# A change to a kernel

A Trainium2 kernel in raw Bass. Each change is traced through the code before it is run; then its result is given, and at the end why.

## The inputs

From the reference program:

~~~python
kernel_name = 'mk_gnn_resnorm_d4_gnn_r16_d8a6ab'
~~~

The reference program's inputs, by name, type and shape:

~~~text
x: float32 [6250, 128]
src: int32 [206250]
dst: int32 [206250]
edge_attr_50: float32 [206250, 50]
edge_type_16: int32 [206250]
edge_weight: float32 [206250]
node_type_8: int32 [6250]
L0_gnn_W: float32 [128, 128]
L0_gnn_att_src: float32 [4, 32]
L0_gnn_att_dst: float32 [4, 32]
L0_gnn_gat_bias: float32 [128]
L0_gnn_skip_W: float32 [128, 128]
L0_gnn_skip_b: float32 [128]
L0_gnn_ln_g: float32 [128]
L0_gnn_ln_b: float32 [128]
L1_gnn_Wlin: float32 [128, 128]
L1_gnn_blin: float32 [128]
L1_gnn_gamma: float32 [128]
L1_gnn_beta: float32 [128]
L1_gnn_Wg: float32 [128, 128]
L1_gnn_bg: float32 [128]
L2_gnn_type_emb: float32 [8, 128]
L2_gnn_Wk: float32 [256, 128]
L2_gnn_Wq: float32 [256, 128]
L2_gnn_Wv: float32 [256, 128]
L2_gnn_rel_scale: float32 [16, 8]
L2_gnn_Wo: float32 [128, 128]
L2_gnn_bo: float32 [128]
L2_gnn_Wskip: float32 [256, 128]
L2_gnn_gamma: float32 [128]
L2_gnn_beta: float32 [128]
L3_gnn_mlp_w1: float32 [128, 50]
L3_gnn_mlp_b1: float32 [128]
L3_gnn_mlp_w2: float32 [128, 128]
L3_gnn_mlp_b2: float32 [128]
L3_gnn_lin1_w: float32 [128, 128]
L3_gnn_lin2_w: float32 [128, 128]
L3_gnn_lin2_b: float32 [128]
L3_gnn_lin_w: float32 [128, 128]
L3_gnn_lin_b: float32 [128]
~~~

## The kernel

This version passes the check below. Parts that the changes do not touch are left out, as marked.

~~~python
from contextlib import ExitStack
import numpy as np
import concourse.bass as bass
from concourse import mybir
F32 = mybir.dt.float32
BF16 = mybir.dt.bfloat16
I32 = mybir.dt.int32
U32 = mybir.dt.uint32
ALU = mybir.AluOpType
ACT = mybir.ActivationFunctionType
AX = mybir.AxisListType
P = 128
N = 6250
E = 206250
KT = 4
SLOTS = 4
ROUND = KT * SLOTS
NR = -(-E // (P * ROUND))
T = NR * ROUND
EP = T * P
CT = 10
PARTS = 2
PT = CT // PARTS
PN = PT * P
QN = PN // 2
CN = CT * P
NC = -(-(N + P) // CN)
NP = NC * CN
NT = NP // P
# ... lines 30 to 32 left out
H0, C0 = 4, 32
H2, C2 = 8, 16
ROW0 = P + 2 * H0
TP = -(-T // P)
Z0 = 2 * H0 + 1
QR = ROUND * H0
# ... lines 39 to 44 stand in the diff
SP_CAP = 20.0
TW = 6470
class Steps:
    def __init__(self, engine, sem, base=0):
        self.engine, self.sem, self.base, self.n = engine, sem, base, 0
    def mark(self, ins):
        ins.then_inc(self.sem, 1)
        self.n += 1
    def settle(self):
        self.engine.wait_ge(self.sem, self.base + self.n)
    def link(self, ins):
        self.mark(ins)
        self.settle()
class Arena:
    def __init__(self, tensor, lo, hi):
        self.t, self.at, self.hi = tensor, lo, hi
    def take(self, *dims, parts=P, dtype=F32):
        n = int(np.prod(dims))
        words = n if dtype in (F32, I32, U32) else -(-n // 2)
        v = self.t[0:parts, self.at:self.at + words]
        self.at += words
        assert self.at <= self.hi, (self.at, self.hi)
        if dtype != F32:
            v = v.bitcast(dtype)
# ... lines 69 to 72 left out
def over(ap, *shape):
    while len(ap.shape) < len(shape):
        ap = ap.unsqueeze(len(ap.shape))
    return ap.to_broadcast(list(shape))
def build(nc, a, out):
    ctx = ExitStack()
    with ctx:
# ... lines 80 to 82 left out
        def sem(name):
            layer_sems.append(nc.alloc_semaphore(name=name))
            return layer_sems[-1]
        passed = {e: nc.alloc_semaphore(name=f"passed_{e}") for e in ("sync", "gpsimd", "scalar", "vector", "tensor")}
        def met(engine):
            name = {nc.sync: "sync", nc.gpsimd: "gpsimd", nc.scalar: "scalar", nc.vector: "vector", nc.tensor: "tensor"}[engine]
            engine.sem_inc(passed[name], 1)
# ... lines 90 to 93 left out
        def sems(name, n=SLOTS):
            return [sem(f"{name}{b}") for b in range(n)]
# ... lines 96 to 100 left out
        kv_d = scratch("hgt_kv_table", (NP, 2 * P))
        q_d = scratch("hgt_q_table", (NP, P))
# ... lines 103 to 106 left out
        xT = sb("xT", [P, NP])
        xn = sb("xn", [P, NT, P])
        AC = sb("AC", [P, T * 2 * H0])
        PM = sb("PM", [P, T * H2])
        TMP = sb("TMP", [P, TW])
# ... lines 112 to 115 left out
        iota_p = sb("iota_p", [P, 1])
        ident = sb("ident", [P, P])
# ... lines 118 to 120 left out
        dinv = sb("dinv", [P, NT])
        degs = sb("degs", [P, 3, NT])
        deg, dgc, dgw = degs[:, 0, :], degs[:, 1, :], degs[:, 2, :]
        WA = sb("WA", [P, 3 * P])
        WB = sb("WB", [P, 5 * P])
        rows = sb("rows", [P, 3 * P])
        cols = sb("cols", [P, 16])
        typ = sb("typ", [P, 5 * P])
# ... lines 129 to 133 left out
        PS = [ctx.enter_context(nc.psum_tensor(f"ps{i}", [P, 2, 512], F32)) for i in range(4)]
        def psv(i, *dims, parts=P):
            v = PS[i][0:parts, :, :].rearrange("p a b -> p (a b)")
            n = int(np.prod(dims))
            names = "abcd"[:len(dims)]
            v = v[:, 0:n]
            return v if len(dims) == 1 else v.rearrange(
                f"p ({' '.join(names)}) -> p {' '.join(names)}", **dict(zip(names, dims)))
# ... lines 142 to 144 left out
        acc1 = AC[:, 0:NP]
        hkeep = AC[:, NP:2 * NP].rearrange("p (t f) -> p t f", f=P)
        def table_rows(d, c, width):
            return d[bass.ds(c * CN, CN), 0:width].rearrange("(t p) f -> p t f", p=P)
# ... lines 149 to 156 left out
        c0, v0, w_ready, rows_ready, brk_done, mm, evac, st0 = (sem("start_consts"), sem("start_dve"), sem("start_w_ready"), sem("start_rows_ready"),
            sem("start_breaks"), sem("start_h"), sem("start_h_copied"), sem("start_stores"))
        A = Arena(TMP, 0, TW)
# ... lines 160 to 180 left out
        A = Arena(AC, 0, T * 2 * H0)
# ... lines 182 to 190 left out
        with nc.Block() as block:
            @block.sync
            def _(sp):
# ... lines 194 to 203 left out
                lo = 0
                for hi in STORED:
# ... lines 206 to 208 left out
                    lo = hi
# ... lines 210 to 254 left out
            def _(pe):
                pe.wait_ge(w_ready, 1)
                for n in range(GROUPS):
                    for t in group_tiles(n):
                        if t % CT == 0:
                            pe.wait_ge(ld_x[t // CT], 16)
                        if t == n * GROUP and n >= 8:
                            pe.wait_ge(evac, n - 7)
                        m = nc.tensor.matmul(group_bank(n)[:, t % GROUP * ROW0:(t % GROUP + 1) * ROW0], xT[:, t * P:(t + 1) * P], W_ext, start=True, stop=True)
                    m.then_inc(mm, 1)
# ... lines 265 to 327 left out
        def newton(dve, s, r, v, w):
            s.link(dve.tensor_tensor(w, r, r, ALU.mult))
            s.link(dve.tensor_tensor(w, w, v, ALU.mult))
            s.link(dve.tensor_scalar(w, w, -0.5, 1.5, ALU.mult, ALU.add))
            s.link(dve.tensor_tensor(r, r, w, ALU.mult))
        def rstd_act(act, ln_done, vr, rs, var_ready, rstd_ready, count, extra=0):
            act.wait_ge(var_ready, count + 1)
            nc.scalar.activation(rs, vr, ACT.Ln).then_inc(ln_done, 1)
            act.wait_ge(ln_done, count + 1 + extra)
            nc.scalar.activation(rs, rs, ACT.Exp, scale=-0.5).then_inc(rstd_ready, 1)
# ... lines 338 to 380 left out
        A = Arena(PM, T, T * H2)
# ... lines 382 to 388 left out
        A = Arena(TMP, 0, TW)
# ... lines 390 to 428 left out
        with nc.Block() as block:
# ... lines 430 to 482 left out
            def _(pe):
                pe.sem_inc(agg, AHEAD)
                pe.sem_inc(ad_mm, 2)
                def program(narrow):
# ... lines 487 to 502 left out
                    def sums(i, b, par):
# ... lines 504 to 509 left out
                        for k in range(KT):
                            o, row_ = oh[:, b, k, :], g[:, par, b * KT + k, :]
                            bank, c, start, stop = sum_place(narrow, b, k)
# ... lines 513 to 586 left out
            def _(dve):
# ... lines 588 to 601 left out
                def program(narrow):
                    def add_half(i, h):
                        at = acc2[:, :, bass.ds(first_node(dve, i * ROUND), P)]
# ... lines 605 to 611 left out
                    def rescale_first(i):
                        at = acc2[:, :, bass.ds(first_node(dve, i * ROUND), P)]
# ... lines 614 to 688 left out
        ld, staged, mm, read, used, fs, acts, vrdy, rrdy, lnd, xt, xc = (sem("gat_end_loads"), sem("gat_end_staged"), sem("gat_end_products"),
            sem("gat_end_read"), sem("gat_end_used"), sem("gat_end_dve"), sem("gat_end_exp"), sem("gat_end_var"), sem("gat_end_rstd"),
            sem("gat_end_ln"), sem("gat_end_x_t"), sem("gat_end_x_copied"))
        A = Arena(PM, 0, T * H2)
        rb = A.take(4, P)
        bsum = A.take(P)
        xs = A.take(CN)
        ac = A.take(CN)
# ... lines 697 to 701 left out
        sm, vr, rs = A.take(CT), A.take(CT), A.take(CT)
        def residual_out(dve, s, t, q, sm, vr, rs, vrdy, rrdy, c, per, j, xnew):
            s.link(dve.tensor_tensor(t, t, xn[:, bass.ds(c * CT, CT), :], ALU.add))
            layer_norm(dve, s, t, q, sm, vr, rs, vrdy, rrdy, c * per + j)
            met(dve)
            s.link(dve.tensor_copy(xn[:, bass.ds(c * CT, CT), :], t))
        def part(j):
            return slice(j * PT, (j + 1) * PT)
        def transpose_x(pe, t, banks, xt):
            for j in range(PARTS):
                for k in range(PT):
                    m = nc.tensor.transpose(psv(banks[j], PT, P)[:, k, :], t[:, j * PT + k, :], ident[:, :])
                m.then_inc(xt, 1)
        def keep_x(act, c, banks, xt, xc):
            for j in range(PARTS):
                act.wait_ge(xt, PARTS * c + j + 1)
                met(act)
                nc.scalar.copy(xT[:, bass.ds(c * CN + j * PN, PN)], psv(banks[j], PN)).then_inc(xc, 1)
        with nc.Block() as block:
            @block.sync
            def _(sp):
                for j, n_ in enumerate(("L0_gnn_gat_bias", "L0_gnn_skip_b", "L0_gnn_ln_g", "L0_gnn_ln_b")):
                    sp.dma_start(rb[:, j, :], row_bc(n_)).then_inc(ld, 16)
                sp.wait_ge(ld, 64)
# ... lines 726 to 770 left out
            def _(dve):
# ... lines 772 to 774 left out
                per = 60
                with dve.Fori(0, NC) as c:
# ... lines 777 to 790 left out
                    for j in range(PARTS):
                        tj = t[:, part(j), :]
                        dve.wait_ge(mm, 7 * c + 3 + 3 * j)
                        if j == 0:
                            dve.wait_ge(xc, PARTS * (c + 1))
# ... lines 796 to 809 left out
                    dve.sem_inc(fs, per - s.n)
                    dve.sem_inc(used, 1)
        layer_ends()
        ld, staged, mm, lin, bs, bact, used, stored, row_free = (sem("gcn_loads"), sem("gcn_staged"), sem("gcn_products"), sem("gcn_linear"),
            sem("gcn_dve"), sem("gcn_act"), sem("gcn_used"), sem("gcn_stored"), sem("gcn_row_free"))
        A = Arena(TMP, 0, TW)
        ys = A.take(CN)
        hrow = A.take(CT, P)
        A = Arena(PM, 0, T * H2)
        x1 = A.take(NP)
        sq = A.take(N)
        with nc.Block() as block:
            @block.sync
            def _(sp):
                for j, n_ in enumerate(("L1_gnn_Wlin_T", "L1_gnn_Wg_T")):
                    sp.dma_start(WA[:, j * P:(j + 1) * P], a[n_]).then_inc(ld, 16)
                for j, n_ in enumerate(("L1_gnn_blin", "L1_gnn_gamma", "L1_gnn_beta")):
                    sp.dma_start(cols[:, j:j + 1], col_in(n_)).then_inc(ld, 16)
                sp.sem_inc(row_free, 1)
                with sp.Fori(0, NC) as c:
                    sp.wait_ge(used, c + 2)
                    met(sp)
                    sp.dma_start(table_rows(tab1_d, c, P), hrow).then_inc(stored, 16)
                    sp.wait_ge(stored, 16 * (c + 1))
                    sp.sem_inc(row_free, 1)
            @block.tensor
            def _(pe):
                pe.wait_ge(ld, 80)
                with pe.Fori(0, NC) as c:
                    for j in range(PARTS):
                        pe.wait_ge(lin, PARTS * c + j + 1)
# ... lines 841 to 843 left out
                with pe.Fori(0, NC) as c:
                    pe.wait_ge(staged, c + 1)
                    pe.wait_ge(used, c + 1)
# ... lines 847 to 850 left out
            def _(act):
                act.sem_inc(lin, PARTS)
                act.wait_ge(ld, 80)
                with act.Fori(0, NC) as c:
                    for j in range(PARTS):
                        act.wait_ge(mm, PARTS * c + j + 1)
                        met(act)
                        nc.scalar.activation(x1[:, bass.ds(c * CN + j * PN, PN)].rearrange("p (a b) -> p a b", a=2), PS[j][:, :, 0:QN],
                                             ACT.Identity, bias=cols[:, 0:1]).then_inc(lin, 1)
                act.wait_ge(bs, 3)
                nc.scalar.activation(sq, x1[:, 0:N], ACT.Square, accum_out=cols[:, 4:5]).then_inc(bact, 1)
                act.wait_ge(bs, 5)
                nc.scalar.activation(cols[:, 6:7], cols[:, 5:6], ACT.Ln).then_inc(bact, 1)
                nc.scalar.activation(dinv[:, :], deg, ACT.Ln).then_inc(bact, 1)
                act.wait_ge(bact, 3)
                nc.scalar.activation(cols[:, 6:7], cols[:, 6:7], ACT.Exp, scale=-0.5).then_inc(bact, 1)
                nc.scalar.activation(dinv[:, :], dinv[:, :], ACT.Exp, scale=-0.5).then_inc(bact, 1)
                act.wait_ge(bs, 16)
                with act.Fori(0, NC) as c:
                    act.wait_ge(mm, PARTS * NC + c)
                    met(act)
                    nc.scalar.copy(ys, x1[:, bass.ds(c * CN, CN)]).then_inc(staged, 1)
            @block.vector
            def _(dve):
                s = Steps(dve, bs)
                dve.wait_ge(lin, PARTS * (NC + 1))
                s.link(dve.tensor_reduce(cols[:, 3:4], x1[:, 0:N], AX.X, ALU.add))
                s.link(dve.tensor_scalar(cols[:, 3:4], cols[:, 3:4], -1.0 / N, None, ALU.mult))
                s.link(dve.tensor_scalar(x1, x1, cols[:, 3:4], None, ALU.add))
                dve.wait_ge(bact, 1)
                s.link(dve.tensor_scalar(cols[:, 5:6], cols[:, 4:5], 1.0 / N, BN_EPS, ALU.mult, ALU.add))
                s.link(dve.tensor_copy(dgc, deg))
                dve.wait_ge(bact, 5)
                newton(dve, s, cols[:, 6:7], cols[:, 5:6], cols[:, 7:8])
                newton(dve, s, dinv[:, :], dgc, dgw)
                s.link(dve.tensor_tensor(cols[:, 6:7], cols[:, 6:7], cols[:, 1:2], ALU.mult))
                s.link(dve.tensor_scalar(x1, x1, cols[:, 6:7], cols[:, 2:3], ALU.mult, ALU.add))
                s.link(dve.scalar_tensor_tensor(x1, x1, 0.01, x1, ALU.mult, ALU.max))
                assert s.n == 16
                dve.sem_inc(used, 1)
                with dve.Fori(0, NC) as c:
                    s = Steps(dve, bs, PARTS * c + 16)
                    dve.wait_ge(mm, PARTS * NC + c + 1)
                    dve.wait_ge(row_free, c + 1)
                    for j in range(PARTS):
                        s.link(dve.tensor_tensor(hrow[:, part(j), :], psv(2 + j, PT, P), over(dinv[:, bass.ds(c * CT + j * PT, PT)], P, PT, P), ALU.mult))
                    met(dve)
                    dve.tensor_copy(hkeep[:, bass.ds(c * CT, CT), :], hrow).then_inc(used, 1)
        idx_ready, gath, oh_done, agg, acc_step = sems("gcn_idx"), sems("gcn_gathered"), sem("gcn_onehot"), sem("gcn_sums"), sem("gcn_added")
        ty_ready, ty_done, rel_mm, rel_kept, rel_stored = (sems("gcn_edge_types", 2), sem("gcn_type_onehot"), sem("gcn_rel_product"), sem("gcn_rel_kept"),
                                                           sems("gcn_rel_stored", 2))
        A = Arena(TMP, 0, TW)
        idx = A.take(SLOTS, KT, dtype=U32)
        g = A.take(SLOTS, KT, P)
# ... lines 905 to 910 stand in the diff
        rel_ps = [PS[2][:, j, 0:KT * H2].rearrange("p (k h) -> p k h", h=H2) for j in range(2)]
        with nc.Block() as block:
            @block.sync
            def _(sp):
                def load_idx(i, b):
                    sp.dma_start(idx[:, b, :], a["src_et"][:, bass.ds((i * SLOTS + b) * KT, KT)]).then_inc(idx_ready[b], 16)
                def load_types(i, h):
                    sp.dma_start(types[:, 2 * h:2 * h + 2, :].rearrange("p b e -> p (b e)"),
                                 a["rel_row"][0, bass.ds((i * 2 + h) * HALF * P, HALF * P)].partition_broadcast(NREL)).then_inc(ty_ready[h], 16)
                for b in range(SLOTS):
# ... lines 921 to 926 stand in the diff
                        met(sp)
                        load_idx(i + 1, b)
                        if b % 2:
                            sp.wait_ge(ty_done, i * SLOTS + b + 1)
                            met(sp)
                            load_types(i + 1, b // 2)
            @block.gpsimd
            def _(pool):
                with pool.Fori(0, NR) as i:
                    for b in range(SLOTS):
                        pool.wait_ge(idx_ready[b], 16 * (i + 1))
                        pool.wait_ge(agg, i * SLOTS + b + 1)
                        met(pool)
                        for k in range(KT):
                            pool.indirect_dma_start(
                                out=g[:, b, k, :], out_offset=None, in_=tab1_d,
                                in_offset=bass.IndirectOffsetOnAxis(ap=idx[:, b, k:k + 1], axis=0)).then_inc(gath[b], 16)
# ... lines 944 to 949 stand in the diff
                            n = i * SLOTS + b
                            pe.wait_ge(ty_done, n + 1)
                            pe.wait_ge(rel_kept, n + 1)
                            for k in range(KT):
                                m = nc.tensor.matmul(rel_ps[b % 2][:, k, :], oh16[:, b % 2, k * P:(k + 1) * P], rel, start=True, stop=True)
# ... lines 955 to 958 left out
                            for k in range(KT):
                                bank, c, start, stop = sum_place(narrow, b, k)
                                m = nc.tensor.matmul(PS[bank][:, 0, c:c + P], g[:, b, k, :], oh[:, b % 2, k, :], start=start, stop=stop)
# ... lines 962 to 964 left out
            def _(act):
                act.sem_inc(rel_kept, 2)
                def round_(j, i, par, last):
                    act.wait_ge(rel_stored[par], 16 * j + 16)
                    for b in range(SLOTS):
                        act.wait_ge(rel_mm, i * SLOTS + b + 2)
                        met(act)
                        nc.scalar.copy(relw[:, par, b * KT:(b + 1) * KT, :], rel_ps[b % 2]).then_inc(rel_kept, 1)
                    act.wait_ge(rel_kept, i * SLOTS + SLOTS + 2)
                    met(act)
                    act.dma_start(rel_d[:, bass.ds(i * ROUND * H2, ROUND * H2)], relw[:, par, :, :].rearrange("p t h -> p (t h)")).then_inc(rel_stored[par], 16)
                act.dma_start(rel_d[:, T * H2:(T + ROUND) * H2], ones[:, 0:ROUND * H2]).then_inc(rel_stored[1], 16)
# ... lines 977 to 981 left out
            def _(dve):
                def prepare(n, b):
                    dve.wait_ge(agg, n + 3)
                    dve.tensor_tensor(oh[:, b % 2, :, :], iota_ps.unsqueeze(1).to_broadcast([P, KT, P]),
                                      over(lr[:, bass.ds(n * KT, KT)], P, KT, P), ALU.is_equal).then_inc(oh_done, 1)
                def edge_types(i, b, n):
                    dve.wait_ge(ty_ready[b // 2], 16 * (i + 1))
                    dve.wait_ge(rel_mm, n + 1)
                    dve.tensor_tensor(oh16[:, b % 2, :], types[:, b, :], iota_pp[0:NREL, :].to_broadcast([NREL, KT * P]), ALU.is_equal).then_inc(ty_done, 1)
                def program(narrow):
                    def round_(i, last):
                        for b in range(SLOTS):
# ... lines 994 to 1000 left out
                            accumulate(dve, acc_step, agg, SLOTS, i, b, narrow, lambda first: AC[:, bass.ds(first, P)],
                                       lambda bank, c: PS[bank][:, 0, c:c + P])
                    dve.wait_ge(ty_ready[0], 16)
                    dve.tensor_tensor(oh16[:, 0, :], types[:, 0, :], iota_pp[0:NREL, :].to_broadcast([NREL, KT * P]), ALU.is_equal).then_inc(ty_done, 1)
                    prepare(0, 0)
# ... lines 1006 to 1158 stand in the diff
                                                              sem("hgt_scored"))
        q_mm, top_mm, top, weighed, node_copied, turned, rescaled = (sem("hgt_q_product"), sem("hgt_top_product"), sem("hgt_top"), sem("hgt_weights"),
                                                                     sem("hgt_by_node"), sem("hgt_turned"), sem("hgt_wide_rescaled"))
        padded, ref_kept = sem("hgt_padded"), sem("hgt_reference_kept")
        A = Arena(PM, 0, T * H2)
        g = A.take(2, ROUND, KVW)
        oh = A.take(SLOTS, KT, P)
        lrb = A.take(SLOTS, KT * P)
        A = Arena(TMP, 0, TW)
        idx = A.take(2, ROUND, dtype=U32)
# ... lines 1169 to 1172 left out
        relw = A.take(2, ROUND, H2)
        dot = A.take(ROUND, H2)
        sc = A.take(ROUND, H2)
        best = A.take(1)
        fac = A.take(1)
        best_row = A.take(1, parts=1)
        pair = A.take(2, 2, parts=1)
        q_ps = [PS[0][:, j, :].rearrange("p (k f) -> p k f", f=P) for j in range(2)]
        sums_ps = PS[1][:, 0, 0:P + H2]
        wts = PS[1][:, 1, 0:ROUND * H2].rearrange("p (t h) -> p t h", h=H2)
# ... lines 1183 to 1186 left out
        with nc.Block() as block:
            @block.sync
            def _(sp):
                def load_idx(i, par):
                    sp.dma_start(idx[:, par, :], a["src_et"][:, bass.ds(i * ROUND, ROUND)]).then_inc(idx_ready[par], 16)
                def load_rel(i, par):
                    sp.dma_start(relw[:, par, :, :].rearrange(flat_q), rel_d[:, bass.ds(i * ROUND * H2, ROUND * H2)]).then_inc(rel_ready[par], 16)
                def program(narrow):
                    def load_rows(i, h):
                        sp.dma_start(lrb[:, 2 * h:2 * h + 2, :].rearrange("p b e -> p (b e)"),
                                     lrow_d[0, bass.ds((i * 2 + h) * HALF * P, HALF * P)].partition_broadcast(P)).then_inc(lr_ready[h], 16)
# ... lines 1198 to 1237 left out
            def _(pe):
                pe.sem_inc(agg, AHEAD)
                def program(narrow):
# ... lines 1241 to 1249 left out
                    def sums(i, b, par):
# ... lines 1251 to 1318 left out
            def _(dve):
# ... lines 1320 to 1343 left out
                def program(narrow):
                    def add_half(i, h):
                        at = acc2[:, :, bass.ds(first_node(dve, i * ROUND), P)]
# ... lines 1347 to 1349 left out
                        part_ = PS[2][:, h, 0:2 * P].rearrange("p (a n) -> p a n", a=2)
# ... lines 1351 to 1357 left out
                    def wide_sums(i, par):
                        at = acc2[:, :, bass.ds(first_node(dve, i * ROUND), P)]
# ... lines 1360 to 1445 left out
        ld, tld, staged, mm, used, fs, acts, vrdy, rrdy, lnd, xt, xc = (sem("hgt_end_loads"), sem("hgt_end_types"), sem("hgt_end_staged"),
            sem("hgt_end_products"), sem("hgt_end_used"), sem("hgt_end_dve"), sem("hgt_end_exp"), sem("hgt_end_var"), sem("hgt_end_rstd"),
            sem("hgt_end_ln"), sem("hgt_end_x_t"), sem("hgt_end_x_copied"))
        A = Arena(PM, 0, T * H2)
        rb = A.take(3, P)
        xs = A.take(CN)
        ac = A.take(CN)
# ... lines 1453 to 1458 left out
        nt8 = A.take(CN, parts=NTYPE, dtype=I32)
        oh8 = A.take(CN, parts=NTYPE)
        sm, vr, rs = A.take(CT), A.take(CT), A.take(CT)
        with nc.Block() as block:
            @block.sync
            def _(sp):
                for j, n_ in enumerate(("L2_gnn_bo", "L2_gnn_gamma", "L2_gnn_beta")):
                    sp.dma_start(rb[:, j, :], row_bc(n_)).then_inc(ld, 16)
                with sp.Fori(0, NC) as c:
                    sp.dma_start(nt8, a["type_row"][0, bass.ds(c * CN, CN)].partition_broadcast(NTYPE)).then_inc(tld, 16)
                    sp.wait_ge(used, c + 1)
                    met(sp)
                sp.wait_ge(ld, 48)
# ... lines 1472 to 1489 left out
            def _(pe):
                pe.sem_inc(mm, 1)
                with pe.Fori(0, NC) as c:
# ... lines 1493 to 1498 left out
                    for k in range(CT):
                        w = slice(k * P, (k + 1) * P)
                        ps = psv(2 + k // PT, PT, P)[:, k % PT, :]
# ... lines 1502 to 1508 left out
            def _(dve):
# ... lines 1510 to 1519 left out
                per = 60
# ... lines 1521 to 1549 left out
        ld, cd, ca, bt = sem("sch_loads"), sem("sch_dve"), sem("sch_sin"), sem("sch_bias")
        A = Arena(PM, 0, T * H2)
# ... lines 1552 to 1561 left out
        with nc.Block() as block:
            @block.sync
            def _(sp):
                for dst_, src_ in ((lin1, a["L3_gnn_lin1_w_T"]), (w1, a["L3_gnn_mlp_w1_T"]), (w2, a["L3_gnn_mlp_w2_T"]), (lin2, a["L3_gnn_lin2_w_T"]),
                                   (linw, a["L3_gnn_lin_w_T"]), (cw, a["w_et"]), (b1, col_in("L3_gnn_mlp_b1")), (l2b, col_in("L3_gnn_lin2_b")),
                                   (brow, a["L3_gnn_mlp_b2"].rearrange("(o f) -> o f", o=1))):
                    sp.dma_start(dst_, src_).then_inc(ld, 16)
                sp.wait_ge(ld, 144)
            @block.tensor
            def _(pe):
                pe.wait_ge(ld, 144)
                nc.tensor.matmul(PS[0][0:1, 0, 0:P], ones[:, 0:1], w2, start=True, stop=True).then_inc(bt, 1)
            @block.vector
            def _(dve):
# ... lines 1576 to 1593 left out
                for j in range(3):
                    part = bsplit[32 * j:32 * j + 1, :].rearrange("p (k f) -> p k f", f=P)
# ... lines 1596 to 1599 left out
            def _(act):
                act.wait_ge(cd, 7)
                nc.scalar.activation(wq, wq, ACT.Sin).then_inc(ca, 1)
        staged, mm, evac, stored, row_free = sem("sch_staged"), sem("sch_products"), sem("sch_copied"), sem("sch_stored"), sem("sch_row_free")
        A = Arena(TMP, 0, TW)
        xs = A.take(CN)
# ... lines 1606 to 1608 left out
            def _(sp):
                sp.sem_inc(row_free, 1)
                with sp.Fori(0, NC) as c:
                    sp.wait_ge(evac, PARTS * (c + 1))
                    met(sp)
                    sp.dma_start(table_rows(tab3_d, c, P), hrow).then_inc(stored, 16)
                    sp.wait_ge(stored, 16 * (c + 1))
                    sp.sem_inc(row_free, 1)
            @block.scalar
            def _(act):
                with act.Fori(0, NC) as c:
                    act.wait_ge(mm, c + 1)
                    met(act)
                    nc.scalar.copy(xs, xT[:, bass.ds(c * CN, CN)]).then_inc(staged, 1)
                    act.wait_ge(mm, c + 2)
                    act.wait_ge(row_free, c + 1)
                    for j in range(PARTS):
                        nc.scalar.copy(hrow[:, part(j), :], psv(j, PT, P)).then_inc(evac, 1)
            @block.tensor
            def _(pe):
                pe.sem_inc(mm, 1)
                with pe.Fori(0, NC) as c:
                    pe.wait_ge(staged, c + 1)
                    for k in range(CT):
                        m = nc.tensor.matmul(psv(k // PT, PT, P)[:, k % PT, :], xs[:, k * P:(k + 1) * P], lin1, start=True, stop=True)
                    m.then_inc(mm, 1)
# ... lines 1635 to 1637 left out
        A = Arena(PM, after_cw, T * H2)
# ... lines 1639 to 1643 left out
        A = Arena(TMP, 0, TW)
# ... lines 1645 to 1650 left out
        with nc.Block() as block:
# ... lines 1652 to 1669 left out
            def _(pool):
                with pool.Fori(0, NR) as i:
                    for b in range(SLOTS):
                        pool.wait_ge(idx_ready[b], 16 * (i + 1))
                        pool.wait_ge(msg_done, i * SLOTS + b + 1)
                        met(pool)
                        for k in range(KT):
                            pool.indirect_dma_start(
                                out=g[:, b, k, :], out_offset=None, in_=tab3_d,
                                in_offset=bass.IndirectOffsetOnAxis(ap=idx[:, b, k:k + 1], axis=0)).then_inc(gath[b], 16)
            @block.tensor
            def _(pe):
# ... lines 1682 to 1685 left out
                def filters_out(b, n):
# ... lines 1687 to 1689 left out
                    for k in range(KT):
                        m = nc.tensor.matmul(wb[b % 2][:, k, :], soft[:, b % 2, k * P:(k + 1) * P], w2, start=False, stop=(k == KT - 1),
                                             skip_group_check=True)
                    m.then_inc(w_mm, 1)
                def sums(i, b, n, narrow):
# ... lines 1695 to 1697 left out
                    for k in range(KT):
                        bank, c, start, stop = sum_place(narrow, b, k)
# ... lines 1700 to 1730 left out
            def _(dve):
# ... lines 1732 to 1735 left out
                def messages(i, b, n):
# ... lines 1737 to 1740 left out
                    for k in range(KT):
                        t_ = bass.ds(n * KT + k, 1)
# ... lines 1743 to 1766 left out
        ld, mm, used, fs, acts, vrdy, rrdy, lnd, z_act, st = (sem("sch_end_loads"), sem("sch_end_products"), sem("sch_end_used"), sem("sch_end_dve"),
            sem("sch_end_soft"), sem("sch_end_var"), sem("sch_end_rstd"), sem("sch_end_ln"), sem("sch_end_log"), sem("sch_end_stored"))
        A = Arena(TMP, 0, TW)
# ... lines 1770 to 1773 left out
        sm, vr, rs = A.take(CT), A.take(CT), A.take(CT)
        lb = A.take(P)
        with nc.Block() as block:
            @block.sync
            def _(sp):
                sp.dma_start(lb, row_bc("L3_gnn_lin_b")).then_inc(ld, 16)
                with sp.Fori(0, NC) as c:
                    sp.wait_ge(used, c + 1)
                    met(sp)
                    sp.dma_start(table_rows(out, c, P), xn[:, bass.ds(c * CT, CT), :]).then_inc(st, 16)
                sp.wait_ge(st, 16 * NC)
# ... lines 1785 to 1797 left out
            def _(act):
                with act.Fori(0, NC) as c:
                    s = Steps(act, z_act, 4 * c)
                    act.wait_ge(mm, 2 * c + 1)
                    for j in range(PARTS):
                        s.link(nc.scalar.activation(e_[:, j, :, :], PS[j][:, :, 0:QN], ACT.Relu, bias=cap2, scale=-1.0))
                    s.link(nc.scalar.activation(e_, e_, ACT.Exp, bias=capc, scale=-1.0))
                    s.link(nc.scalar.activation(e_, e_, ACT.Ln, bias=1.0))
                    rstd_act(act, lnd, vr, rs, vrdy, rrdy, c)
            @block.vector
            def _(dve):
                dve.wait_ge(ld, 16)
                dve.sem_inc(acts, 1)
                per = 40
# ... lines 1812 to 1834 left out
    def edges(v, fill, shift=0):
# ... lines 1836 to 1872 left out
~~~

## The check

Each version is built for the chip and then run in the instruction-level simulator with its race detector on. The run must end, and the outputs must be finite and agree with the reference within bounds. A version can fail by a data race, a semaphore race, a deadlock, NaN or inf, wrong values, a read of memory that it has not written, or a refusal by the build. The simulator fills memory that was never written with NaN and refuses most reads of bytes that still belong to an earlier tile.

## Change 1, to the kernel above

~~~diff
--- before.py
+++ after.py
@@ -39,6 +39,7 @@
 GW = P + Z0
 KVW = 2 * P + H2
 NTYPE, NREL, NG = 8, 16, 50
+TY = 64 + NTYPE
 BIG = 1e30
 LN_EPS, BN_EPS, SM_EPS = 1e-5, 1e-5, 1e-16
 LN2 = float(np.log(2.0))
@@ -905,6 +906,13 @@
         oh = A.take(2, KT, P)
         A = Arena(PM, 0, T * H2)
         types = A.take(SLOTS, KT * P, parts=NREL, dtype=I32)
+        hp_ld, hp_mm, hp = sem("hgt_prep_loads"), sem("hgt_prep_type"), sem("hgt_prep_dve")
+        emb_T, T8s = cols[:, 0:NTYPE], rows[0:NTYPE, 0:P]
+        T8b = WA[0:TY, 0:3 * P // 2].bitcast(BF16)
+        tyrow = PM[0:TY, 3328:3328 + NP].bitcast(I32)
+        oh8b = PM[0:TY, 3328 + NP:3328 + NP + NP // 2].bitcast(BF16)
+        t8, t8b = TMP[0:NTYPE, 4000:4000 + 3 * P], TMP[0:NTYPE, 4000 + 3 * P:4000 + 6 * P]
+        type_of = cols[0:TY, NTYPE:NTYPE + 1]
         oh16 = A.take(2, KT * P, parts=NREL)
         relw = A.take(2, ROUND, H2)
         iota_ps, iota_pp = PS[3][:, 1, 0:P], PS[3][:, 1, P:P + 1]
@@ -921,6 +929,14 @@
                     load_idx(0, b)
                 for h in range(2):
                     load_types(0, h)
+                for j, n_ in enumerate(("L2_gnn_Wk", "L2_gnn_Wv", "L2_gnn_Wq", "L2_gnn_Wskip")):
+                    sp.dma_start(WB[:, j * P:(j + 1) * P], a[n_][0:P, :]).then_inc(hp_ld, 16)
+                    sp.dma_start(typ[:, j * P:(j + 1) * P], a[n_][P:2 * P, :]).then_inc(hp_ld, 16)
+                sp.dma_start(WB[:, 4 * P:5 * P], a["L2_gnn_Wo"]).then_inc(hp_ld, 16)
+                sp.dma_start(emb_T, a["L2_gnn_type_emb_T"]).then_inc(hp_ld, 16)
+                sp.wait_ge(hp, 4)
+                for j in range(3):
+                    sp.dma_start(tyrow[32 * j:32 * j + NTYPE, :], a["type_row"][0].partition_broadcast(NTYPE)).then_inc(hp_ld, 16)
                 with sp.Fori(0, NR - 1) as i:
                     for b in range(SLOTS):
                         sp.wait_ge(gath[b], 16 * KT * (i + 1))
@@ -944,6 +960,8 @@
             @block.tensor
             def _(pe):
                 pe.sem_inc(agg, SLOTS)
+                pe.wait_ge(hp_ld, 160)
+                nc.tensor.matmul(PS[3][0:NTYPE, 0, :], emb_T, typ[:, 0:4 * P], start=True, stop=True).then_inc(hp_mm, 1)
                 def program(narrow):
                     with pe.Fori(0, NR) as i:
                         for b in range(SLOTS):
@@ -1006,153 +1024,228 @@
                     with dve.Fori(0, NR - 1) as i:
                         round_(i, False)
                     round_(NR - 1, True)
+                def type_rows():
+                    s = Steps(dve, hp, 4)
+                    s.mark(dve.tensor_copy(type_of[0:NTYPE, :], iota_p[0:NTYPE, :]))
+                    for j in range(1, 3):
+                        s.mark(dve.tensor_copy(type_of[32 * j:32 * j + NTYPE, :], iota_p[0:NTYPE, :]))
+                    dve.wait_ge(hp_mm, 1)
+                    s.mark(dve.tensor_copy(T8s, PS[3][0:NTYPE, 0, 3 * P:4 * P]))
+                    s.link(dve.tensor_copy(t8, PS[3][0:NTYPE, 0, 0:3 * P]))
+                    for j in range(3):
+                        part_ = T8b[32 * j:32 * j + NTYPE, :]
+                        s.link(dve.tensor_copy(part_, t8))
+                        if j < 2:
+                            s.link(dve.tensor_copy(t8b, part_))
+                            s.link(dve.tensor_tensor(t8, t8, t8b, ALU.subtract))
+                    dve.wait_ge(hp_ld, 208)
+                    s.link(dve.tensor_scalar(oh8b, tyrow, type_of, None, ALU.is_equal))
+                dve.memset(tyrow, 0).then_inc(hp, 1)
+                dve.memset(type_of, -1.0).then_inc(hp, 1)
+                dve.memset(T8b, 0.0).then_inc(hp, 1)
+                dve.sem_inc(hp, 1)
+                dve.wait_ge(hp, 4)
                 dve.memset(acc1, 0.0).then_inc(acc_step, 1)
                 dve.tensor_copy(iota_ps, iota_f[:, :]).then_inc(acc_step, 1)
                 dve.tensor_copy(iota_pp, iota_p[:, :]).then_inc(acc_step, 1)
                 dve.wait_ge(acc_step, 3)
                 dve.sem_inc(acc_step, 5)
                 dve.sem_inc(rel_mm, 1)
+                type_rows()
                 either(dve, program)
-        ld, staged, mm, used, fs, acts, vrdy, rrdy, lnd, xt, xc = (sem("gcn_end_loads"), sem("gcn_end_staged"), sem("gcn_end_products"), sem("gcn_end_used"),
-            sem("gcn_end_dve"), sem("gcn_end_exp"), sem("gcn_end_var"), sem("gcn_end_rstd"), sem("gcn_end_ln"), sem("gcn_end_x_t"), sem("gcn_end_x_copied"))
+        GROUPS4 = -(-NT // KT)
+        BATCHES = ((0, 4), (4, 8), (8, GROUPS4))
+        def tiles_of(n):
+            return range(n * KT, min((n + 1) * KT, NT))
+        def tiles_in(batch):
+            return range(batch[0] * KT, min(batch[1] * KT, NT))
+        def span_of(batch):
+            return slice(batch[0] * KT, min(batch[1] * KT, NT))
+        def group_ps(bank, n):
+            return PS[bank // 2][:, bank % 2, 0:len(tiles_of(n)) * P].rearrange("p (k f) -> p k f", f=P)
+        def variance(dve, s, st, w, at):
+            me, mo = st[:, at, 1], st[:, at, 4]
+            s.mark(dve.tensor_tensor(w["diff"][:, at], me, mo, ALU.subtract))
+            s.mark(dve.scalar_tensor_tensor(w["var"][:, at], st[:, at, 2], P * LN_EPS, st[:, at, 5], ALU.add, ALU.add))
+            s.mark(dve.tensor_tensor(w["mean2"][:, at], me, mo, ALU.add))
+            s.settle()
+            s.link(dve.scalar_tensor_tensor(w["diff"][:, at], w["diff"][:, at], 0.25, w["diff"][:, at], ALU.mult, ALU.mult))
+            s.link(dve.scalar_tensor_tensor(w["var"][:, at], w["var"][:, at], 1.0 / P, w["diff"][:, at], ALU.mult, ALU.add))
+        def scale_and_shift(dve, s, w, at):
+            newton(dve, s, w["rstd"][:, at], w["var"][:, at], w["diff"][:, at])
+            s.link(dve.scalar_tensor_tensor(w["shift"][:, at], w["mean2"][:, at], -0.5, w["rstd"][:, at], ALU.mult, ALU.mult))
+        ld, acc_t, t_read, top_ready, logs, lse_ready, var_ready, rstd_ready, rstd_ln, scaled = (
+            sem("gcn_end_loads"), sem("gcn_end_acc_t"), sem("gcn_end_acc_read"), sem("gcn_end_max"), sem("gcn_end_logs"), sem("gcn_end_exps"),
+            sem("gcn_end_var"), sem("gcn_end_rstd"), sem("gcn_end_rstd_ln"), sem("gcn_end_scaled"))
+        normed, x_t, x_copied, kvq_mm, ev_act, ev_dve, stored, fs = (sem("gcn_end_x"), sem("gcn_end_x_t"), sem("gcn_end_x_copied"), sem("hgt_products"),
+            sem("hgt_copied_act"), sem("hgt_copied_dve"), sems("hgt_stored", 3), sem("gcn_end_dve"))
         A = Arena(TMP, 0, TW)
-        ac = A.take(CN)
-        t = A.take(CT, P)
-        q = A.take(CT, P)
-        sm, vr, rs, ls = A.take(CT), A.take(CT), A.take(CT), A.take(CT)
+        kvq = A.take(3, KT, 3 * P)
+        st = A.take(NT, 6)
+        w = {k: A.take(NT) for k in ("diff", "var", "mean2", "rstd", "shift")}
+        mx, nmx, sums, lse = A.take(NT), A.take(NT), A.take(NT), A.take(NT)
         bg = A.take(P)
+        t = PM[:, 0:NP].rearrange("p (t f) -> p t f", f=P)
+        junk = acc1.rearrange("p (t f) -> p t f", f=P)
+        def by_act(n):
+            return n < BATCHES[0][1] * KT or n % 2 == 0
+        ACT_TILES = [n for n in range(NT) if by_act(n)]
+        DVE_TILES = [n for n in range(NT) if not by_act(n)]
+        def copied(engine, upto):
+            acts, dves = sum(n < upto for n in ACT_TILES), sum(n < upto for n in DVE_TILES)
+            if acts:
+                engine.wait_ge(ev_act, acts)
+            if dves:
+                engine.wait_ge(ev_dve, dves)
         with nc.Block() as block:
             @block.sync
             def _(sp):
                 sp.dma_start(bg, row_bc("L1_gnn_bg")).then_inc(ld, 16)
+                for n in range(GROUPS4):
+                    lo, hi = tiles_of(n)[0], tiles_of(n)[-1] + 1
+                    copied(sp, hi)
+                    met(sp)
+                    rows_ = kvq[:, n % 3, 0:hi - lo, :]
+                    sp.dma_start(kv_d[lo * P:hi * P, :].rearrange("(t p) f -> p t f", p=P), rows_[:, :, 0:2 * P]).then_inc(stored[n % 3], 16)
+                    sp.dma_start(q_d[lo * P:hi * P, :].rearrange("(t p) f -> p t f", p=P), rows_[:, :, 2 * P:3 * P]).then_inc(stored[n % 3], 16)
+                for j in range(3):
+                    sp.wait_ge(stored[j], 32 * len(range(j, GROUPS4, 3)))
                 sp.wait_ge(ld, 16)
+            @block.tensor
+            def _(pe):
+                def turn_sums(batch):
+                    for n in range(*batch):
+                        if n >= 2:
+                            pe.wait_ge(t_read, n - 1)
+                        for k, t_ in enumerate(tiles_of(n)):
+                            m = nc.tensor.transpose(group_ps(n % 2, n)[:, k, :], AC[:, t_ * P:(t_ + 1) * P], ident[:, :])
+                        m.then_inc(acc_t, 1)
+                def turn_x(n):
+                    pe.wait_ge(normed, tiles_of(n)[-1] + 1)
+                    if n >= 2:
+                        pe.wait_ge(x_copied, n - 1)
+                    for k, t_ in enumerate(tiles_of(n)):
+                        m = nc.tensor.transpose(group_ps(2 + n % 2, n)[:, k, :], xn[:, t_, :], ident[:, :])
+                    m.then_inc(x_t, 1)
+                def products(n):
+                    pe.wait_ge(x_copied, n + 1)
+                    for t_ in tiles_of(n):
+                        if t_ >= 4:
+                            copied(pe, t_ - 3)
+                        ps = PS[2 + t_ % 4 // 2][:, t_ % 2, 0:3 * P]
+                        nc.tensor.matmul(ps, xT[:, t_ * P:(t_ + 1) * P], WB[:, 0:3 * P], start=True, stop=False, skip_group_check=True)
+                        nc.tensor.matmul(ps, oh8b[:, t_ * P:(t_ + 1) * P], T8b, start=False, stop=True, skip_group_check=True).then_inc(kvq_mm, 1)
+                for batch in BATCHES:
+                    turn_sums(batch)
+                for lo, hi in BATCHES:
+                    turn_x(lo)
+                    for n in range(lo, hi):
+                        if n + 1 < hi:
+                            turn_x(n + 1)
+                        products(n)
             @block.scalar
             def _(act):
-                with act.Fori(0, NC) as c:
-                    act.wait_ge(mm, c + 1)
-                    met(act)
-                    nc.scalar.copy(ac, AC[:, bass.ds(c * CN, CN)]).then_inc(staged, 1)
-                    act.wait_ge(acts, 4 * c + 1)
-                    nc.scalar.activation(q, t, ACT.Exp).then_inc(acts, 1)
-                    act.wait_ge(acts, 4 * c + 3)
-                    nc.scalar.activation(ls, ls, ACT.Ln).then_inc(acts, 1)
-                    rstd_act(act, lnd, vr, rs, vrdy, rrdy, c)
-                    keep_x(act, c, (2, 3), xt, xc)
-            @block.tensor
-            def _(pe):
-                pe.sem_inc(mm, 1)
-                pe.sem_inc(xc, PARTS)
-                with pe.Fori(0, NC) as c:
-                    pe.wait_ge(staged, c + 1)
-                    for k in range(CT):
-                        m = nc.tensor.transpose(psv(k // PT, PT, P)[:, k % PT, :], ac[:, k * P:(k + 1) * P], ident[:, :])
-                    m.then_inc(mm, 1)
-                    pe.wait_ge(used, c + 1)
-                    pe.wait_ge(xc, PARTS * (c + 1))
-                    transpose_x(pe, t, (2, 3), xt)
+                def exps(j):
+                    act.wait_ge(top_ready, j + 1)
+                    for t_ in tiles_in(BATCHES[j]):
+                        m = nc.scalar.activation(junk[:, t_, :], t[:, t_, :], ACT.Exp, bias=nmx[:, t_:t_ + 1], accum_out=sums[:, t_:t_ + 1])
+                    m.then_inc(logs, 1)
+                    act.wait_ge(logs, 2 * j + 1)
+                    at = span_of(BATCHES[j])
+                    nc.scalar.activation(sums[:, at], sums[:, at], ACT.Ln).then_inc(logs, 1)
+                def rstds(j):
+                    at = span_of(BATCHES[j])
+                    act.wait_ge(var_ready, j + 1)
+                    nc.scalar.activation(w["rstd"][:, at], w["var"][:, at], ACT.Ln).then_inc(rstd_ln, 1)
+                    act.wait_ge(rstd_ln, j + 1)
+                    nc.scalar.activation(w["rstd"][:, at], w["rstd"][:, at], ACT.Exp, scale=-0.5).then_inc(rstd_ready, 1)
+                def norm(j):
+                    act.wait_ge(scaled, j + 1)
+                    for t_ in tiles_in(BATCHES[j]):
+                        nc.scalar.activation(xn[:, t_, :], t[:, t_, :], ACT.Identity, scale=w["rstd"][:, t_:t_ + 1], bias=w["shift"][:, t_:t_ + 1]).then_inc(normed, 1)
+                def keep_x(n):
+                    act.wait_ge(x_t, n + 1)
+                    lo, hi = tiles_of(n)[0] * P, (tiles_of(n)[-1] + 1) * P
+                    nc.scalar.copy(xT[:, lo:hi].rearrange("p (k f) -> p k f", f=P), group_ps(2 + n % 2, n)).then_inc(x_copied, 1)
+                def copies(n):
+                    for t_ in tiles_of(n):
+                        if by_act(t_):
+                            if t_ == tiles_of(n)[0] and n >= 3:
+                                act.wait_ge(stored[n % 3], 32 * (n // 3))
+                            act.wait_ge(kvq_mm, t_ + 1)
+                            nc.scalar.copy(kvq[:, n % 3, t_ % KT, :], PS[2 + t_ % 4 // 2][:, t_ % 2, 0:3 * P]).then_inc(ev_act, 1)
+                def finish(lo, hi):
+                    keep_x(lo)
+                    for n in range(lo, hi):
+                        if n + 1 < hi:
+                            keep_x(n + 1)
+                        copies(n)
+                exps(0)
+                exps(1)
+                rstds(0)
+                norm(0)
+                finish(*BATCHES[0])
+                exps(2)
+                rstds(1)
+                norm(1)
+                finish(*BATCHES[1])
+                rstds(2)
+                norm(2)
+                finish(*BATCHES[2])
             @block.vector
             def _(dve):
+                s = Steps(dve, fs)
+                def logits(j):
+                    for n in range(*BATCHES[j]):
+                        at = slice(tiles_of(n)[0], tiles_of(n)[-1] + 1)
+                        dve.wait_ge(acc_t, n + 1)
+                        s.link(dve.tensor_tensor(t[:, at, :], group_ps(n % 2, n), hkeep[:, at, :], ALU.add))
+                        dve.sem_inc(t_read, 1)
+                        for t_ in tiles_of(n):
+                            s.mark(dve.scalar_tensor_tensor(t[:, t_, :], t[:, t_, :], dinv[:, t_:t_ + 1], bg, ALU.mult, ALU.add))
+                        s.settle()
+                        s.mark(dve.tensor_reduce(mx[:, at], t[:, at, :], AX.X, ALU.max))
+                    s.settle()
+                    at = span_of(BATCHES[j])
+                    s.link(dve.tensor_scalar(nmx[:, at], mx[:, at], -1.0, None, ALU.mult))
+                    dve.sem_inc(top_ready, 1)
+                def residual(j):
+                    at = span_of(BATCHES[j])
+                    dve.wait_ge(logs, 2 * j + 2)
+                    s.link(dve.tensor_tensor(lse[:, at], sums[:, at], mx[:, at], ALU.add))
+                    for t_ in tiles_in(BATCHES[j]):
+                        s.mark(dve.scalar_tensor_tensor(t[:, t_, :], t[:, t_, :], lse[:, t_:t_ + 1], xn[:, t_, :], ALU.subtract, ALU.add))
+                    s.settle()
+                    for t_ in tiles_in(BATCHES[j]):
+                        s.mark(dve.bn_stats(out=st[:, t_, :], in_=t[:, t_, :]))
+                    s.settle()
+                    variance(dve, s, st, w, at)
+                    dve.sem_inc(var_ready, 1)
+                def scales(j):
+                    dve.wait_ge(rstd_ready, j + 1)
+                    scale_and_shift(dve, s, w, span_of(BATCHES[j]))
+                    dve.sem_inc(scaled, 1)
+                def copies(j):
+                    for t_ in tiles_in(BATCHES[j]):
+                        if not by_act(t_):
+                            n = t_ // KT
+                            if t_ % KT == 1 and n >= 3:
+                                dve.wait_ge(stored[n % 3], 32 * (n // 3))
+                            dve.wait_ge(kvq_mm, t_ + 1)
+                            dve.tensor_copy(kvq[:, n % 3, t_ % KT, :], PS[2 + t_ % 4 // 2][:, t_ % 2, 0:3 * P]).then_inc(ev_dve, 1)
                 dve.wait_ge(ld, 16)
-                per = 30
-                with dve.Fori(0, NC) as c:
-                    s = Steps(dve, fs, c * per)
-                    dve.wait_ge(mm, c + 2)
-                    dve.wait_ge(xc, PARTS * (c + 1))
-                    for j in range(PARTS):
-                        s.link(dve.tensor_tensor(t[:, part(j), :], psv(j, PT, P), hkeep[:, bass.ds(c * CT + j * PT, PT), :], ALU.add))
-                    s.link(dve.tensor_tensor(t, t, over(dinv[:, bass.ds(c * CT, CT)], P, CT, P), ALU.mult))
-                    s.link(dve.tensor_tensor(t, t, bg.unsqueeze(1).to_broadcast([P, CT, P]), ALU.add))
-                    s.link(dve.tensor_reduce(sm, t, AX.X, ALU.max))
-                    s.link(dve.tensor_tensor(t, t, over(sm, P, CT, P), ALU.subtract))
-                    dve.sem_inc(acts, 1)
-                    dve.wait_ge(acts, 4 * c + 2)
-                    s.link(dve.tensor_reduce(ls, q, AX.X, ALU.add))
-                    dve.sem_inc(acts, 1)
-                    dve.wait_ge(acts, 4 * c + 4)
-                    s.link(dve.tensor_tensor(t, t, over(ls, P, CT, P), ALU.subtract))
-                    residual_out(dve, s, t, q, sm, vr, rs, vrdy, rrdy, c, 1, 0, xn)
-                    dve.sem_inc(fs, per - s.n)
-                    dve.sem_inc(used, 1)
+                logits(0)
+                logits(1)
+                residual(0)
+                logits(2)
+                scales(0)
+                residual(1)
+                scales(1)
+                residual(2)
+                copies(1)
+                scales(2)
+                copies(2)
         layer_ends()
-        ld, ts, td = sem("hgt_prep_loads"), sem("hgt_prep_type"), sem("hgt_prep_dve")
-        T8kvq, T8s = WA[0:NTYPE, 0:3 * P], rows[0:NTYPE, 0:P]
-        embT = TMP[:, 0:NTYPE]
-        names = ("L2_gnn_Wk", "L2_gnn_Wv", "L2_gnn_Wq", "L2_gnn_Wskip")
-        with nc.Block() as block:
-            @block.sync
-            def _(sp):
-                for j, n_ in enumerate(names):
-                    sp.dma_start(WB[:, j * P:(j + 1) * P], a[n_][0:P, :]).then_inc(ld, 16)
-                    sp.dma_start(typ[:, j * P:(j + 1) * P], a[n_][P:2 * P, :]).then_inc(ld, 16)
-                sp.dma_start(WB[:, 4 * P:5 * P], a["L2_gnn_Wo"]).then_inc(ld, 16)
-                sp.dma_start(embT, a["L2_gnn_type_emb_T"]).then_inc(ld, 16)
-                sp.wait_ge(ld, 16 * 10)
-            @block.tensor
-            def _(pe):
-                pe.wait_ge(ld, 16 * 10)
-                nc.tensor.matmul(PS[0][0:NTYPE, 0, :], embT, typ[:, 0:4 * P], start=True, stop=True).then_inc(ts, 1)
-            @block.vector
-            def _(dve):
-                dve.wait_ge(ts, 1)
-                s = Steps(dve, td)
-                s.link(dve.tensor_copy(T8kvq, PS[0][0:NTYPE, 0, 0:3 * P]))
-                s.link(dve.tensor_copy(T8s, PS[0][0:NTYPE, 0, 3 * P:4 * P]))
-        tld, staged, mm, evac, ohd, stored, row_free = (sem("hgt_type_loads"), sem("hgt_staged"), sem("hgt_products"), sem("hgt_copied"),
-            sem("hgt_type_onehot"), sem("hgt_stored"), sem("hgt_row_free"))
-        A = Arena(TMP, 0, TW)
-        xs = A.take(CN)
-        nt8 = A.take(CN, parts=NTYPE, dtype=I32)
-        oh8 = A.take(CN, parts=NTYPE)
-        kvq = Arena(PM, 0, T * H2).take(CT, 3 * P)
-        pairs = CT // 2
-        def load_types(sp, c, tld):
-            sp.dma_start(nt8, a["type_row"][0, bass.ds(c * CN, CN)].partition_broadcast(NTYPE)).then_inc(tld, 16)
-        with nc.Block() as block:
-            @block.sync
-            def _(sp):
-                sp.sem_inc(row_free, 1)
-                with sp.Fori(0, NC) as c:
-                    sp.wait_ge(row_free, c + 1)
-                    met(sp)
-                    load_types(sp, c, tld)
-                    sp.wait_ge(evac, pairs * (c + 2) - 1)
-                    met(sp)
-                    sp.dma_start(table_rows(kv_d, c, 2 * P), kvq[:, :, 0:2 * P]).then_inc(stored, 16)
-                    sp.dma_start(table_rows(q_d, c, P), kvq[:, :, 2 * P:3 * P]).then_inc(stored, 16)
-                    sp.wait_ge(stored, 32 * (c + 1))
-                    sp.sem_inc(row_free, 1)
-            @block.vector
-            def _(dve):
-                with dve.Fori(0, NC) as c:
-                    dve.wait_ge(tld, 16 * (c + 1))
-                    dve.wait_ge(mm, pairs * c + 1)
-                    dve.tensor_scalar(oh8, nt8, iota_p[0:NTYPE, 0:1], None, ALU.is_equal).then_inc(ohd, 1)
-            @block.scalar
-            def _(act):
-                act.sem_inc(evac, pairs - 1)
-                with act.Fori(0, NC) as c:
-                    act.wait_ge(mm, pairs * c + 1)
-                    met(act)
-                    nc.scalar.copy(xs, xT[:, bass.ds(c * CN, CN)]).then_inc(staged, 1)
-                    act.wait_ge(row_free, c + 1)
-                    met(act)
-                    for j in range(pairs):
-                        act.wait_ge(mm, pairs * c + j + 2)
-                        nc.scalar.copy(kvq[:, 2 * j:2 * j + 2, :], PS[j % 4][:, :, 0:3 * P]).then_inc(evac, 1)
-            @block.tensor
-            def _(pe):
-                pe.sem_inc(mm, 1)
-                with pe.Fori(0, NC) as c:
-                    pe.wait_ge(staged, c + 1)
-                    pe.wait_ge(ohd, c + 1)
-                    for k in range(CT):
-                        if k in (0, 8):
-                            pe.wait_ge(evac, pairs * c + pairs - 1 + k // 8)
-                        ps = PS[k // 2 % 4][:, k % 2, 0:3 * P]
-                        nc.tensor.matmul(ps, xs[:, k * P:(k + 1) * P], WB[:, 0:3 * P], start=True, stop=False)
-                        m = nc.tensor.matmul(ps, oh8[:, k * P:(k + 1) * P], T8kvq, start=False, stop=True)
-                        if k % 2 == 1:
-                            m.then_inc(mm, 1)
         idx_ready, g_ready = sems("hgt_idx", 2), [sems(f"hgt_gathered{par}_") for par in range(2)]
         lr_ready, q_ready, rel_ready = sems("hgt_local_dst", 2), sems("hgt_q_rows", 2), sems("hgt_rel_rows", 2)
         ohT_done, oh_done, msg_done, agg, acc_step, scored = (sem("hgt_dst_onehot"), sem("hgt_onehot"), sem("hgt_messages"), sem("hgt_sums"), sem("hgt_added"),
~~~

### Trace

1. The diff, in order.
 - TY = 72 is added.
 - The GCN edge block gains semaphores hp_ld, hp_mm and hp, and views emb_T, T8s, T8b, tyrow, oh8b, t8, t8b and type_of in cols, rows, WA, PM and TMP.
 - sync gains ten weight loads and three tyrow loads, all on hp_ld.
 - TensorE gains a wait at 160 and one matmul into PS[3] half 0.
 - VectorE gains three memsets, a sem_inc and type_rows.
 - The GCN end and both HGT preparation blocks become one unrolled block over 50 tiles, in 13 groups and three batches, on PS[0] to PS[3].

2. Sizes. NR = ceil(206250/2048) = 101, T = 1616, PM = 12928 words, NC = 5, NP = 6400, NT = 50. The edge block's PM arena takes types 2048, oh16 1024 and relw 256, which ends at 3328. tyrow is 3328..9728 and oh8b is 9728..12928, ending exactly at PM's end. In TMP, idx 16 + g 2048 + oh 1024 = 3088, below t8 at 4000, and t8b ends at 4768 < 6470. The end block takes 4608 + 300 + 250 + 200 + 128 = 5486 of 6470. It fits. There t is PM 0..6400, which overlaps only the spent tyrow, not oh8b.

3. hp counting. Three memsets plus `dve.sem_inc(hp, 1)` make 4, and `dve.wait_ge(hp, 4)` precedes every later hp mark. sync's `sp.wait_ge(hp, 4)` therefore needs exactly those four. The tyrow loads follow the zeroing of tyrow, so that pair is ordered. In type_rows the base is 4. Three type_of copies, T8s and t8 make 9, and the link on t8 settles all five.

4. hp_ld counting. Eight loads into WB and typ, one of Wo and one of emb_T give 10 * 16 = 160. Then sync executes `sp.wait_ge(hp, 4)`, followed by three loads `sp.dma_start(tyrow[32 * j:...` each `.then_inc(hp_ld, 16)`, total 208. TensorE executes `pe.wait_ge(hp_ld, 160)` and then reads emb_T and typ. Question: can the tyrow increments fill part of that 160?

5. What stands between the tenth load and the eleventh is only hp >= 4. Those four increments come from VectorE memsets and a sem_inc, none of which waits on hp_ld. No `sp.wait_ge(hp_ld, 160)` comes before the tyrow loads. All thirteen DMAs can be in flight together. Issue order on sync is no help: the Trainium skill's DMA page says completion is not FIFO per issuing engine, and that two in-flight DMAs sharing a semaphore can fill each other's count. Example: emb_T has posted 0 of 16, the other nine 144, tyrow j = 0 posts 16, and hp_ld is 160. The TensorE wait passes with emb_T not landed. The same happens with fractions, since each DMA posts up to sixteen separate increments. The wait can be met by different increments, and the read of cols[:, 0:8] or typ is then unordered with its DMA.

6. The later `dve.wait_ge(hp_ld, 208)` is the full total, so it is sound. It does not help TensorE, whose matmul precedes it: VectorE first waits `hp_mm, 1`. The wait at 160 remains open.

7. Operands in type_rows. tyrow int32 with a [72,1] fp32 scalar writes a bf16 one-hot in SBUF. Rows 8..31 and 40..63 hold tyrow 0 against type_of -1, giving 0, and T8b is 0 there from the memset. Start partitions are 0, 32 and 64. T8b is 192 words = 384 bf16, matching 3 * P. The three-way bf16 split keeps the precision of t8. These close.

8. PS[3] half 0 holds the type product for VectorE. sum_place's banks are left out, but edge sums need one-hots from prepare(0, 0), which VectorE issues after type_rows. A reuse of that bank is held behind the reads.

9. End block, accumulator side. Group n transposes into PS[0] half n % 2, and for n >= 2 waits t_read >= n - 1. Group 2 waits for the add of group 0; group 12 waits 11, the add of group 10. exps(j) writes junk over AC, but waits top_ready j + 1, which follows acc_t for every group in the batch. Batches are tiles 0..15, 16..31 and 32..49, disjoint, so later transposes read other columns.

10. End block, deadlock question. TensorE turns all sums first, needing logits(2), which sits after residual(0), which needs logs >= 2. ScalarE gives that in exps(0) with top_ready 1. rstds(0) needs var_ready 1 and norm(0) needs scaled 1, both from VectorE in order. finish on batch 0 needs only TensorE and stores. scales(1) needs rstd_ready 2, reached after that finish and exps(2). copies(1) precedes scales(2), and needs kvq_mm up to 32, fed by norm(1). No cycle.

11. kvq slots. Group 3 reuses slot 0 and waits stored[0] >= 32; group 12 waits 32 * 4 = 128 after groups 0, 3, 6 and 9. Group 12 has tiles 48 (ScalarE) and 49 (VectorE, 49 % 4 = 1), and both wait. Its store follows both copies, so the slot's count is unambiguous. In PSUM, tile t_ waits for copied(t_ - 3), the reader of tile t_ - 4 in the same bank.

12. Values. variance forms (M2e + M2o + 128 eps)/128 + diff²/4 and shift = -mean * rstd, the LayerNorm statistics. The log-softmax subtracts lse = ln(sum) + max. No wrong value is seen.

13. Weighing. The end block's ordering closes. The open place is step 5: `pe.wait_ge(hp_ld, 160)` shares its semaphore with three loads that nothing holds until the first ten finish. This happens early, before the edge loops, and an order-based detector can find it whatever the actual timing. The forecast is a semaphore race on hp_ld, with the matmul operand race as its consequence.

Verdict before the run: it fails with a semaphore race (chance of passing: 10 in 100).

### Result

The version failed with a semaphore race.

~~~text
SemaphoreRace: PE (I-5697) waits for semaphore $132 hgt_prep_loads >= 160, which can be met by SP (I-5521) (incremented it to 16), SP (I-5522) (incremented it to 32), SP (I-5523) (incremented it to 48), SP (I-5524) (incremented it to 64), SP (I-5525) (incremented it to 80), SP (I-5526) (incremented it to 96), SP (I-5527) (incremented it to 112), SP (I-5528) (incremented it to 128), SP (I-5529) (incremented it to 144), SP (I-5530) (incremented it to 160) and also by SP (I-5524) (incremented it to 64), SP (I-5525) (incremented it to 80), SP (I-5526) (incremented it to 96), SP (I-5527) (incremented it to 112), SP (I-5528) (incremented it to 128), SP (I-5529) (incremented it to 144), SP (I-5530) (incremented it to 160), SP (I-5532) (incremented it to 176), SP (I-5533) (incremented it to 192), SP (I-5534) (incremented it to 208): on hardware the wait may pass after either.
~~~

## Trying a fix

Step 5 found this fault. PE's `pe.wait_ge(hp_ld, 160)` is I-5697; the alternative set replaces I-5521 to I-5523 with the tyrow loads I-5532 to I-5534. Those three must follow the ten counted completions, which one wait on sync supplies without another semaphore.

~~~diff
--- before.py
+++ after.py
@@ -935,4 +935,5 @@
                 sp.dma_start(WB[:, 4 * P:5 * P], a["L2_gnn_Wo"]).then_inc(hp_ld, 16)
                 sp.dma_start(emb_T, a["L2_gnn_type_emb_T"]).then_inc(hp_ld, 16)
+                sp.wait_ge(hp_ld, 160)
                 sp.wait_ge(hp, 4)
                 for j in range(3):
~~~

Sync now issues the tyrow loads only after all ten earlier loads have landed, so no uncounted increment can fill 160, and 208 remains the full total. The new wait depends on nothing but those ten loads and closes no cycle. The space and the counts stay as they were. The remaining risk is a second fault in left-out edge lines or in the long unrolled end block, whose printed waits recount correctly. Chance of passing: 83 in 100.

The patched version passed the check.

The run confirms that the added `sp.wait_ge(hp_ld, 160)` removes the fault; the patched version was not run on a chip. It cures the fault, but sync's later DMAs give up their overlap with the ten loads. "Those three must follow the ten counted completions" is too strong: a semaphore of their own for the `tyrow` loads, with VectorE waiting for 48 on it, would also make both waits full totals.

## Why change 1 failed

The deciding rule is on the Trainium skill's DMA page: a threshold on a semaphore shared by in-flight DMAs can be filled by a later DMA's increments, and completion is not FIFO per issuing engine. An uncounted increment is safe once it is ordered after the wait or after the increments that the wait counted.

Before the change, the ten preparation loads had `ld` to themselves and `pe.wait_ge(ld, 16 * 10)` was its full total; the type rows were loaded on `tld` in a later block. On a chip the wait could pass before the operands landed, and the matmul could read stale `emb_T` or `typ`; that is harm by the skill page, though not run there.

The trace in hindsight. The forecast was right. Step 5 decided it, and its count holds.

Step 2 is false in "which overlaps only the spent tyrow": `t` covers PM 0..6400, so it also covers `types`, `oh16` and `relw` in 0..3328, and `tyrow` only from 3328 to 6400.

Step 8 rested on left-out lines for the banks of `sum_place`. The patched version keeps the end block unchanged, so its passing run finds none of the deadlock, slot or value faults that steps 9 to 12 looked for. The trace named no second fault apart from the operand race that follows from the same wait.

To carry over. When loads are added on a semaphore that another engine waits on at a partial total, check that something holds the later loads until the earlier ones have completed or until that wait has passed, or give the later loads a semaphore of their own. A wait on another semaphore between them helps only if it implies one of those two orders; the wait on `hp` here implies neither.
